# A change to a kernel

A Trainium2 kernel in raw Bass. Each change is traced through the code before it is run; then its result is given, and at the end why.

## The inputs

From the reference program:

~~~python
kernel_name = 'mk_adj_preln_d2_adj_r2_d2f1ac'
_drawn_inputs = setup_inputs
def setup_inputs(seed: int=0):
    np.random.seed(seed)
    _w = jnp.asarray
    def _rec_inputs():
        import jax
        import jax.numpy as jnp
        _gk = jax.random.key(seed)
        x = -0.000929 + 1 * jax.random.normal(jax.random.fold_in(_gk, 1), (8192, 128), jnp.float32)
        _a = jax.random.bernoulli(jax.random.fold_in(_gk, 2), 0.000976562, (8192, 8192))
        adj = _a.astype(jnp.int32)
        return (x, adj)
    x, adj = _rec_inputs()
    def _L0_gnn_setup():
        import jax, jax.numpy as jnp
        import numpy as np
        N = 4096
        D_IN = 128
        D_OUT = 128
        ALPHA = 0.2
        NEG = -9000000000000000.0
        key = jax.random.key(seed)
        k1, k2, k3, k4 = jax.random.split(key, 4)
        input = jax.random.normal(k1, (N, D_IN), dtype=jnp.float32)
        adj = jax.random.randint(k2, (N, N), 0, 2, dtype=jnp.int32)
        lim_w = 1.414 * np.sqrt(6.0 / (D_IN + D_OUT))
        W = jax.random.uniform(k3, (D_IN, D_OUT), jnp.float32, -lim_w, lim_w)
        lim_a = 1.414 * np.sqrt(6.0 / (2 * D_OUT + 1))
        a = jax.random.uniform(k4, (2 * D_OUT, 1), jnp.float32, -lim_a, lim_a)
        return {'input': input, 'adj': adj, 'W': W, 'a': a}
    _L0_gnn_all = _L0_gnn_setup()
    _L0_gnn_in = {k: v for k, v in _L0_gnn_all.items() if k in ('W', 'a')}
    del _L0_gnn_all
    def _L1_gnn_setup():
        import jax, jax.numpy as jnp
        import numpy as np
        N = 4096
        IN_F = 128
        OUT_F = 128
        ALPHA = 0.2
        NEG_INF = -9000000000000000.0
        key = jax.random.key(seed)
        k1, k2, k3, k4 = jax.random.split(key, 4)
        h = jax.random.normal(k1, (N, IN_F), dtype=jnp.float32)
        adj = jax.random.randint(k2, (N, N), 0, 2, dtype=jnp.int32)
        W = jax.random.normal(k3, (IN_F, OUT_F), dtype=jnp.float32) * (1.0 / np.sqrt(IN_F))
        limit = 1.414 * np.sqrt(6.0 / (2 * OUT_F + 1))
        a = jax.random.uniform(k4, (2 * OUT_F, 1), dtype=jnp.float32, minval=-limit, maxval=limit)
        return {'h': h, 'adj': adj, 'W': W, 'a': a}
    _L1_gnn_all = _L1_gnn_setup()
    _L1_gnn_in = {k: v for k, v in _L1_gnn_all.items() if k in ('W', 'a')}
    del _L1_gnn_all
    return {'x': x, 'adj': adj, 'L0_gnn_W': _L0_gnn_in['W'], 'L0_gnn_a': _L0_gnn_in['a'], 'L1_gnn_W': _L1_gnn_in['W'], 'L1_gnn_a': _L1_gnn_in['a']}
def setup_inputs(seed=0):
    import zlib
    import numpy as np
    out = dict(_drawn_inputs(seed))
    spreads = {}
    factors = {}
    for name, (base, spread) in spreads.items():
        noise = np.random.default_rng([zlib.crc32(name.encode()), seed]).standard_normal(out[name].shape)
        drawn = base * np.exp(spread * noise) if base else spread * noise
        out[name] = jnp.asarray(drawn.astype(out[name].dtype))
    for name, factor in factors.items():
        out[name] = (out[name] * factor).astype(out[name].dtype)
    return out
~~~

## The kernel

This version passes the check below. Parts that the changes do not touch are left out, as marked.

~~~python
from contextlib import ExitStack, contextmanager
import concourse.bass as bass
from concourse import mybir
P = 128
ALPHA = 0.2
NEG = -9000000000000000.0
EPS = 1e-5
ALU = mybir.AluOpType
ACT = mybir.ActivationFunctionType
F32 = mybir.dt.float32
BF16 = mybir.dt.bfloat16
I32 = mybir.dt.int32
U32 = mybir.dt.uint32
AX_X = mybir.AxisListType.X
D = 128
S2, S1 = D, D + 1
AUG = D + 2
ONE = D + 2
ROW = D + 4
CAND = 8
SLOTS = 32
DEG, OWN = SLOTS, SLOTS + 1
OWN_X = SLOTS + 4
OWN_S1 = OWN_X + D
REC = OWN_X + ROW
CW = 2048
BW = 512
BANKS = 2
W4 = 4
GROUPS = 4
LAG = 4
LOW = 256
def weights_stage(nc, const, W_dram, a_dram):
    L = len(W_dram)
    ident, waug = const["ident"], const["waug"]
    with ExitStack() as ctx:
# ... lines 37 to 43 left out
        turned = signal(nc, const, "w_turned")
        kept = signal(nc, const, "wt_kept")
        scored = signal(nc, const, "wa_scored")
        done = signal(nc, const, "waug_done")
# ... lines 48 to 55 left out
        def _(pool):
            nc.gpsimd.memset(ident[:], 0.0).then_inc(blank, 1)
            pool.wait_ge(blank, 1)
            nc.gpsimd.affine_select(out=ident[:], in_=ident[:], compare_op=ALU.not_equal, fill=1.0,
                                    base=0, pattern=[[-1, P]], channel_multiplier=1).then_inc(drawn, 1)
# ... lines 61 to 86 left out
def node_transform(nc, const, layer, x_dram, table, self_rows, s2_line, only_if=None):
    N = x_dram.shape[0]
    tag = "" if only_if is None else "again"
    Q = 4
    STEPS = N // (Q * P)
    x_v = x_dram.rearrange("(s q p) d -> s p q d", q=Q, p=P)
    t_v = table.rearrange("(s q p) d -> s p q d", q=Q, p=P)
    self_v = self_rows.rearrange("(s q p) d -> s p q d", q=Q, p=P)
    mean_wh = const["mean_wh"]
    ident, waug, eps = const["ident"], const["waug"], const["eps"]
    with ExitStack() as ctx:
        def sb(name, shape):
            return ctx.enter_context(nc.sbuf_tensor(f"{name}{tag}{layer}", shape, F32))
        def sem(name):
            return signal(nc, const, f"{name}{tag}{layer}")
        x_in = sb("x_in", [P, 2, Q, ROW])
# ... lines 103 to 112 left out
        ps_h = [ctx.enter_context(nc.psum_tensor(f"ps_h{b}_{tag}{layer}", [P, Q, P], F32)) for b in range(2)]
        ps_w = [ctx.enter_context(nc.psum_tensor(f"ps_w{b}_{tag}{layer}", [P, Q, 256], F32)) for b in range(2)]
        summed = sem("h_summed")
# ... lines 116 to 120 left out
        x_loaded = [sem(f"x_loaded{b}_") for b in range(2)]
# ... lines 122 to 125 left out
        stat = sem("stat")
        aggr = sem("aggr")
        rooted = sem("rooted")
        inverted = sem("inverted")
        normed = sem("normed")
        turned = sem("turned")
# ... lines 132 to 134 left out
        padded = sem("padded")
# ... lines 136 to 223 left out
def dense_attention(nc, const, layer, table, s2_line, adj, x_dram, dst, only_if=None):
    N = x_dram.shape[0]
    NB = N // P
    CW = 2048
    NCH = N // CW
# ... lines 229 to 232 left out
    ident = const["ident"]
    x_v = x_dram.rearrange("(t p) d -> t p d", p=P)
# ... lines 235 to 237 left out
    with ExitStack() as ctx:
        def sb(name, shape, dt=F32):
            return ctx.enter_context(nc.sbuf_tensor(f"{name}{layer}", shape, dt))
# ... lines 241 to 251 left out
        x_in = sb("d_x", [P, D])
        rden = sb("d_rden", [P, 1])
        o = sb("d_o", [P, D])
        low = sb("d_low", [P, D])
        ex = sb("d_ex", [P, D])
        res = sb("d_res", [P, D])
        fin = sb("d_fin", [P, D])
        ps_t = [ctx.enter_context(nc.psum_tensor(f"d_pst{b}_{layer}", [P, KQ, P], F32)) for b in range(2)]
        ps_o = ctx.enter_context(nc.psum_tensor(f"d_pso_{layer}", [P, ONE + 1], F32))
# ... lines 261 to 263 left out
        x_loaded = sem("d_x_loaded")
        x_free = sem("d_x_free")
        step = sem("d_step")
# ... lines 267 to 269 left out
        turned = sem("d_turned")
        kept = sem("d_kept")
        summed = sem("d_summed")
        o_step = sem("d_o_step")
        low_ready = sem("d_low_ready")
        ex_ready = sem("d_ex_ready")
        fin_ready = sem("d_fin_ready")
# ... lines 277 to 371 left out
def constants_stage(nc, const, N):
    NT = N // P
    GT = NT // GROUPS
    s = signals(nc, "const", ["c_blank", "c_drawn", "c_numbered", "c_moved"])
    blank, drawn, numbered, moved = s["c_blank"], s["c_drawn"], s["c_numbered"], s["c_moved"]
    col, lift, ones_bf, after = const["col"], const["lift"], const["ones_bf"], const["after"]
    with ExitStack() as ctx:
# ... lines 379 to 392 left out
        def _(pool):
# ... lines 394 to 396 left out
            nc.gpsimd.iota(col[0:1, :], [[0, N // LOW], [1, LOW]], base=0, channel_multiplier=0,
                           allow_small_or_imprecise_dtypes=True).then_inc(drawn, 1)
            nc.gpsimd.affine_select(out=lift[:], in_=lift[:], compare_op=ALU.not_equal, fill=float(N),
                                    base=0, pattern=[[-1, P]], channel_multiplier=1).then_inc(drawn, 1)
            nc.gpsimd.affine_select(out=after[:], in_=ones_bf[:], compare_op=ALU.is_ge, fill=0.0,
                                    base=0, pattern=[[-1, P]], channel_multiplier=1).then_inc(drawn, 1)
            nc.gpsimd.iota(const["falling"][:], [[-1, SLOTS]], base=SLOTS - 1, channel_multiplier=0,
                           allow_small_or_imprecise_dtypes=True).then_inc(drawn, 1)
            nc.gpsimd.iota(const["slot"][:], [[1, SLOTS]], base=0, channel_multiplier=0,
                           allow_small_or_imprecise_dtypes=True).then_inc(drawn, 1)
            nc.gpsimd.iota(const["first_row"][:], [[P, GT]], base=0, channel_multiplier=0,
                           allow_small_or_imprecise_dtypes=True).then_inc(drawn, 1)
        @block.sync
        def _(sp):
            sp.wait_ge(numbered, 1)
            sp.wait_ge(blank, 3)
            sp.dma_start(col[1:2, :], col_high[:]).then_inc(moved, 16)
            sp.wait_ge(moved, 16)
    finish(nc, s)
def pipeline_stage(nc, const, stage, x, adj, table, self_rows, records, out, scan=None, transform=False,
                   order=None, attend=None, lin=None, close=False):
    N = adj.shape[0]
    NT = N // P
    GT = NT // GROUPS
    NCH = N // CW
    BPC = CW // BW
    HPC = BPC // BANKS
    HALVES = N // BW // BANKS
    NBLK = N // BW
    ROUNDS = SLOTS // CAND
    OPS = 2 * ROUNDS + 1
# ... lines 428 to 433 stand in the diff
    A0, ASKIP = attend[1] if attend else (0, 0)
    AN = attend[2] if attend else 0
    M0, MSKIP = lin[0:2] if lin else (0, 0)
    MN = lin[2] if lin else 0
    ident, waug, eps, slot = const["ident"], const["waug"], const["eps"], const["slot"]
    mean_wh = const["mean_wh"]
    keys, crowded, cand = const["keys"], const["crowded"], const["cand"]
    rec, rec_all, near = const["rec"], const["rec_all"], const["near"]
    rec_f, all_f = rec[:].bitcast(F32), rec_all[:].bitcast(F32)
    count_of, head, taken_of = const["count_of"], const["head"], const["taken_of"]
    ps_keys, ps_o, ps_lin, ps_h = const["ps_keys"], const["ps_o"], const["ps_lin"], const["ps_h"]
    adj_in, edge, lin_rows = const["adj_in"], const["edge"], const["lin_rows"]
    mv_all, rstd_all, h_sums = const["mv_all"], const["rstd_all"], const["h_sums"]
    adj_v = adj.rearrange("(t p) (c w) -> t c p w", p=P, w=CW)
# ... lines 448 to 461 stand in the diff
        names += ["l_rooted", "l_inverted", "l_normed", "l_named", "l_turned", "l_relued", "l_multiplied", "l_ready"]
    if transform or close:
# ... lines 464 to 467 left out
    S = lambda n: s[n]
    with ExitStack() as ctx:
        def sb(name, shape, dt=F32):
            return ctx.enter_context(nc.sbuf_tensor(f"{name}_{stage}", shape, dt))
        if scan is not None:
            rest = sb("rest", [P, 2, NBLK * CAND])
            top = sb("top", [P, SLOTS])
        if transform:
            x_in = sb("x_in", [P, 2, Q, ROW])
# ... lines 477 to 483 left out
            x_v = x.rearrange("(s q p) d -> s p q d", q=Q, p=P)
            t_v = table[0].rearrange("(s q p) d -> s p q d", q=Q, p=P)
            self_v = self_rows.rearrange("(s q p) d -> s p q d", q=Q, p=P)
        if order is not None:
# ... lines 488 to 498 left out
        if attend:
            idx = [sb(f"idx{b}", [P, SLOTS], U32) for b in range(2)]
            taken = sb("taken", [1, NT])
            taken_sum = sb("taken_sum", [1, NT])
            pen = sb("pen", [P, SLOTS])
            alone = sb("alone", [P, 1])
            base = sb("base", [P, D])
            e = sb("e", [P, SLOTS])
            neg_max = sb("neg_max", [P, 1])
# ... lines 508 to 514 stand in the diff
            ex = sb("ex", [P, D])
# ... lines 516 to 521 stand in the diff
            std_all = sb("std_all", [P, MN])
            x_hat1 = sb("x_hat1", [P, 2, D])
            h_t1 = sb("h_t1", [P, D])
        if transform or close:
# ... lines 526 to 530 left out
        FIRST = max(2, LAG if order is not None else 0, ASKIP + 2 if attend else 0, MSKIP + 2 if lin else 0)
        LAST = min([STEPS] + [AN] * (attend is not None) + [MN] * (lin is not None)) - 2
        def steps(engine, body):
# ... lines 534 to 542 left out
            for i in range(hi, STEPS // 2):
                pair(i, 2 * i)
        def attends(at):
            return attend is not None and ASKIP <= at < AN
        def lins(at):
            return lin is not None and MSKIP <= at < MN
        @block.sync
        def _(sp):
            if order is not None:
                sp.dma_start(rec_f[:, :, OWN_X:REC], by_tile(self_rows)[:, order * GT:(order + 1) * GT, :]).then_inc(S("own_loaded"), 16)
            def near_is_there(step, b):
                got = sp.value_load(taken_of[0:1, bass.ds(step + A0, 1)], min_val=16, max_val=16 * SLOTS * NT)
                sp.wait_ge(S(f"gathered{b}"), got)
                sp.sem_inc(S("near_ready"), 1)
            def adj_chunks(step, chunks):
# ... lines 558 to 569 stand in the diff
                    return
                adj_chunks(step, range(NCH - 1))
# ... lines 572 to 579 stand in the diff
        @block.gpsimd
# ... lines 581 to 595 stand in the diff
                pool.wait_ge(S("own_loaded"), 16)
                pool.wait_ge(S("ids_drawn"), 1)
                for t in range(GT):
                    pool.indirect_dma_start(records, bass.IndirectOffsetOnAxis(ap=rank_i[:, t:t + 1], axis=0),
                                            rec[:, t, :], None, bounds_check=N - 1, oob_is_err=False).then_inc(S("rec_scattered"), 16)
            def load_records():
                pool.wait_ge(S("counts_ready"), 1)
                pool.wait_ge(S("rec_scattered"), 16 * GT)
                pool.dma_start(rec_all[:, order * GT:(order + 1) * GT, :],
                               by_tile(records)[:, order * GT:(order + 1) * GT, :]).then_inc(S("rec_loaded"), 16)
            def gather(step, i, b):
                here = step - ASKIP
                count = pool.value_load(count_of[0:1, bass.ds(step + A0, 1)], min_val=0, max_val=SLOTS)
                pool.wait_ge(S("idx_ready"), here + 1)
                pool.nop(nofuse=True)
                pool.wait_ge(S("parts_ready"), here + 1)
                pool.nop(nofuse=True)
                def one(k):
                    pool.indirect_dma_start(near[b][:, k, :], None, table[layer], bass.IndirectOffsetOnAxis(ap=idx[b][:, k:k + 1], axis=0),
                                            bounds_check=N - 1, oob_is_err=False).then_inc(S(f"gathered{b}"), 16)
                def slots_from(k):
                    with pool.If(count > k):
# ... lines 618 to 620 left out
                for k in range(W4):
                    one(k)
                yield
                slots_from(W4)
            def scatter(step, i, b, skip):
                here = step - skip
# ... lines 627 to 675 left out
        def _(dve):
# ... lines 677 to 679 left out
            def listing(n, step, b):
# ... lines 681 to 683 left out
                if n == 0:
                    dve.wait_ge(S("picked"), 2 + HALVES * step)
                    nc.vector.reduce_max(crowded[:, bass.ds(step, 1)], cand[:, b, :, CAND - 1], AX_X).then_inc(S("listed"), 1)
                elif n == OPS - 1:
                    dve.wait_ge(S("listed"), at)
                    nc.vector.tensor_copy(keys[:, bass.ds(step, 1), :].rearrange("p o k -> p (o k)"), top[:]).then_inc(S("listed"), 1)
# ... lines 690 to 698 left out
            def transforming(n, step, i, b):
                if n in (0, 1):
                    if n == 0:
                        dve.wait_ge(S(f"x_loaded{b}"), 16 * i + 16)
                    for q in (2 * n, 2 * n + 1):
                        nc.vector.bn_stats(stats[:, q, :], x_in[:, b, q, 0:D]).then_inc(S("stat"), 1)
                elif n in (2, 3):
                    dve.wait_ge(S("stat"), Q * step + 2 * (n - 1))
                    dve.nop(nofuse=True)
                    for q in (2 * n - 4, 2 * n - 3):
                        nc.vector.bn_aggr(mv[:, q, :], stats[:, q, :]).then_inc(S("aggr"), 1)
                elif n == 6:
                    dve.wait_ge(S("rooted"), step + 1)
                    nc.vector.reciprocal(rstd[:], std[:]).then_inc(S("inverted"), 1)
                elif n in (7, 8):
                    dve.wait_ge(S("inverted"), step + 1)
                    dve.wait_ge(S("turned"), step + 1)
                    for q in (2 * n - 14, 2 * n - 13):
                        op = nc.vector.tensor_scalar(x_hat[:, q, :], x_in[:, b, q, 0:D], mv[:, q, 0:1], rstd[:, q:q + 1],
# ... lines 718 to 724 stand in the diff
                a = step + A0
                deg = all_f[:, bass.ds(a, 1), DEG:DEG + 1].rearrange("p o d -> p (o d)")
                own_s1 = all_f[:, bass.ds(a, 1), OWN_S1:OWN_S1 + 1].rearrange("p o d -> p (o d)")
                own_x = all_f[:, bass.ds(a, 1), OWN_X:OWN_X + D].rearrange("p o d -> p (o d)")
                if n == 0:
                    dve.wait_ge(S("near_ready"), here + 1)
                    nc.vector.tensor_scalar(e[:], near[b][:, :, S2], own_s1, None, ALU.add).then_inc(S("step"), 1)
                    nc.vector.tensor_scalar(pen[:], slot[:], deg, BIG, ALU.is_lt, ALU.mult).then_inc(S("step"), 1)
                elif n == 1:
                    dve.wait_ge(S("step"), done + 1)
                    nc.vector.scalar_tensor_tensor(e[:], e[:], ALPHA, e[:], ALU.mult, ALU.max).then_inc(S("step"), 1)
                elif n == 2:
                    dve.wait_ge(S("step"), done + 3)
                    nc.vector.scalar_tensor_tensor(e[:], pen[:], NEG, e[:], ALU.add, ALU.min).then_inc(S("step"), 1)
                elif n == 3:
                    dve.wait_ge(S("step"), done + 4)
                    nc.vector.tensor_reduce(neg_max[:], e[:], AX_X, ALU.max, negate=True).then_inc(S("max_ready"), 1)
                elif n == 4:
                    nc.vector.tensor_scalar(alone[:], deg, 0.0, None, ALU.is_equal).then_inc(S("step"), 1)
                elif n == 5:
                    dve.wait_ge(S("exp_ready"), here + 1)
                    dve.wait_ge(S("step"), done + 5)
                    nc.vector.scalar_tensor_tensor(p[:], slot[:], deg, p_all[:], ALU.is_lt, ALU.mult, accum_out=den[:]).then_inc(S("p_ready"), 1)
                elif n == 6:
                    dve.wait_ge(S("p_ready"), here + 1)
# ... lines 750 to 782 stand in the diff
                nc.vector.tensor_copy(idx[b][:], rec_all[:].bitcast(U32)[:, bass.ds(step + A0, 1), 0:SLOTS].rearrange("p o k -> p (o k)")).then_inc(S("idx_ready"), 1)
# ... lines 784 to 790 stand in the diff
                    mean = mv_all[:, bass.ds(m, 1), 0:1].rearrange("p o d -> p (o d)")
                    nc.vector.tensor_copy(out_idx[:, b:b + 1], rec_all[:].bitcast(U32)[:, bass.ds(m, 1), OWN:OWN + 1].rearrange("p o d -> p (o d)")).then_inc(S("l_named"), 1)
                    nc.vector.tensor_scalar(x_hat1[:, b, :], own_x, mean, rstd_all[:, bass.ds(m, 1)], ALU.subtract, ALU.mult).then_inc(S("l_normed"), 1)
            def order_rows():
# ... lines 795 to 804 left out
                nc.vector.tensor_tensor(member[:], const["falling"][:].unsqueeze(2).to_broadcast([P, SLOTS, GT]),
                                        bounded[:].unsqueeze(1).to_broadcast([P, SLOTS, GT]), ALU.is_equal).then_inc(S("member_ready"), 1)
                link(nc.vector.scalar_tensor_tensor(far[:], valid[:], -FAR, got, ALU.mult, ALU.add))
                link(nc.vector.tensor_scalar(rec[:, :, 0:SLOTS], far[:], FAR - N, None, ALU.add))
# ... lines 809 to 811 left out
                link(nc.vector.tensor_tensor_scan(upto[:], one[:].to_broadcast([P, SLOTS * GT]), ps_lin[:, 1, :SLOTS * GT], 0.0, ALU.mult, ALU.add))
                link(nc.vector.tensor_tensor(upto_own[:], upto[:], ps_lin[:, 0, :SLOTS * GT], ALU.subtract))
                link(nc.vector.tensor_tensor(upto_own[:], upto_own[:], member[:].rearrange("p c t -> p (c t)"), ALU.mult))
                link(nc.vector.reduce_sum(rank[:], upto_own[:].rearrange("p (c t) -> p t c", t=GT), AX_X))
                nc.vector.tensor_scalar(rank_i[:], rank[:], float(order * GT * P), None, ALU.add).then_inc(S("ranked"), 1)
                link(nc.vector.tensor_tensor(above[:], upto[0:1, :].rearrange("p (c t) -> p t c", t=GT)[:, GT - 1:GT, 0:SLOTS - 1].to_broadcast([1, GT, SLOTS - 1]),
                                             const["first_row"][:].unsqueeze(2).to_broadcast([1, GT, SLOTS - 1]), ALU.is_gt))
                mine = head[0:1, order * GT:(order + 1) * GT]
                link(nc.vector.reduce_sum(mine, above[:], AX_X))
                link(nc.vector.tensor_scalar(mine, mine, float(W4), None, ALU.max))
                link(nc.vector.tensor_copy(count_of[0:1, order * GT:(order + 1) * GT], mine))
                dve.sem_inc(S("counts_ready"), 1)
# ... lines 824 to 827 left out
            def take():
# ... lines 829 to 833 left out
                for b in range(2):
                    nc.vector.tensor_tensor_scan(taken_sum[0:1, b:n:2], const["one"][0:1, :].to_broadcast([1, n // 2]),
                                                 taken[0:1, b:n:2], 0.0, ALU.mult, ALU.add).then_inc(ts, 1)
                dve.wait_ge(ts, 3)
                nc.vector.tensor_copy(taken_of[0:1, lo:hi], taken_sum[0:1, 0:n]).then_inc(S("taken_ready"), 1)
            if transform:
                nc.vector.memset(rows[:], 1.0).then_inc(S("padded"), 1)
                nc.vector.memset(x_in[:, :, :, D:ROW], 0.0).then_inc(S("padded"), 1)
            if attend and not ASKIP:
                for b in range(2):
                    indices(b, b, None)
            if order is not None:
                order_rows()
            if attend:
                take()
            if lin:
                dve.wait_ge(S("l_rooted"), 1)
                nc.vector.reciprocal(rstd_all[:, M0 + MSKIP:M0 + MN], std_all[:, MSKIP:MN]).then_inc(S("l_inverted"), 1)
                dve.wait_ge(S("l_inverted"), 1)
            def body(step, i, b, at):
                for n in range(17):
                    if scan is not None and n < NBLK:
                        if n % BANKS == 0:
                            h = n // BANKS
                            dve.wait_ge(S("keyed"), HALVES * step + h + 1)
# ... lines 859 to 861 left out
                            op.then_inc(S("picked"), 1)
                    if scan is not None and n < OPS:
# ... lines 864 to 869 stand in the diff
                        indices(step + 2, b, at)
# ... lines 871 to 876 stand in the diff
            if transform or close:
                dve.wait_ge(S("relued" if transform else "l_relued"), GT if transform else MN - MSKIP + 1)
                width = GT if transform else NT
# ... lines 880 to 883 left out
                nc.vector.tensor_scalar(mean_wh[:], ps_o[:, 0:D], 1.0 / N, None, ALU.mult).then_inc(S("mean_ready"), 1)
            if close:
                nc.vector.reduce_max(flag[:], const["over"][:], AX_X).then_inc(S("flagged"), 1)
                dve.wait_ge(S("flags_summed"), 1)
# ... lines 888 to 893 stand in the diff
                act.sem_inc(S("edge_ready"), NCH)
            def sign(step, c):
                act.wait_ge(S(f"adj_loaded{c}"), 16 * step + 16)
                nc.scalar.activation(edge[:, c, :], adj_in[:, c, :], ACT.Sign).then_inc(S("edge_ready"), 1)
# ... lines 898 to 908 stand in the diff
                        act.wait_ge(S("keyed"), HALVES * step + HPC * (c + 1))
                        sign(step + 1, c)
                here = step - ASKIP
                there = step - MSKIP
                a, m = step + A0, step + M0
                if attends(at):
                    act.wait_ge(S("max_ready"), here + 1)
                    nc.scalar.activation(p_all[:], e[:], ACT.Exp, bias=neg_max[:, 0:1]).then_inc(S("exp_ready"), 1)
                if transform:
                    act.wait_ge(S("aggr"), Q * step + Q)
# ... lines 919 to 924 stand in the diff
                    def weigh(k):
                        for j in range(k, k + W4):
                            nc.scalar.activation(parts[:, j, :], near[b][:, j, 0:D], ACT.Copy, scale=p[:, j:j + 1])
                        if k + W4 < SLOTS:
                            with act.If(count > k + W4):
# ... lines 930 to 947 stand in the diff
                if NCH > 3:
                    next_sign(3)
                if lins(at):
                    act.wait_ge(S("l_multiplied"), there + 2)
                    act.wait_ge(S("out_free"), there + 1)
                    nc.scalar.activation(lin_rows[:, b, 0:AUG], ps_lin[:, 1, 0:AUG], ACT.Copy).then_inc(S("l_ready"), 1)
                    nc.scalar.activation(all_f[:, bass.ds(m, 1), OWN_S1:OWN_S1 + 1].rearrange("p o d -> p (o d)"),
                                         ps_lin[:, 1, S1:S1 + 1], ACT.Copy).then_inc(S("l_ready"), 1)
                if transform:
                    wide = ps_lin[:].rearrange("p a (h w) -> p (a h) w", w=256)
                    act.wait_ge(S("multiplied"), step + 1)
                    act.wait_ge(S("row_free"), step + 1)
# ... lines 960 to 965 stand in the diff
                flat = member[:].rearrange("p c t -> p (c t)")
                pe.wait_ge(S("member_ready"), 1)
# ... lines 968 to 976 stand in the diff
                pe.sem_inc(S("turned"), 1)
            if lin:
# ... lines 979 to 989 stand in the diff
                        pe.wait_ge(S("picked"), HALVES * step + h + 1)
                        for w in range(BANKS):
# ... lines 992 to 994 left out
                        if h % HPC == 0:
                            pe.wait_ge(S("edge_ready"), NCH + NCH * step + c + 1)
# ... lines 997 to 1001 left out
                    if transform and h == 5 * HALVES // 8:
                        pe.wait_ge(S("normed"), step + 1)
# ... lines 1004 to 1021 stand in the diff
                if transform:
                    pe.wait_ge(S("relued"), step + 1)
                    wide = ps_lin[:].rearrange("p a (h w) -> p (a h) w", w=256)
                    for q in range(Q):
                        op = nc.tensor.matmul(wide[:, q, 0:AUG], h_t[:, q, :], waug[:, 0, :], start=True, stop=True)
                    op.then_inc(S("multiplied"), 1)
                if lins(at):
# ... lines 1029 to 1034 stand in the diff
            if close:
                pe.wait_ge(S("flagged"), 1)
                nc.tensor.matmul(ps_h[0:1, 0:1], flag[:], const["one"][:], start=True, stop=True).then_inc(S("flags_summed"), 1)
    finish(nc, s)
def gat_kernel(nc, x, adj, W0, a0, W1, a1, out):
    N = x.shape[0]
    NT = N // P
    GT = NT // GROUPS
# ... lines 1043 to 1047 left out
    with ExitStack() as ctx:
        def sb(name, shape, dt=F32):
            return ctx.enter_context(nc.sbuf_tensor(name, shape, dt))
        const = {
            "ident": sb("ident", [P, P]),
            "waug": sb("waug", [P, 2, AUG]),
            "eps": sb("eps", [P, 1]),
            "mean_wh": sb("mean_wh", [P, D]),
# ... lines 1056 to 1060 left out
        with ExitStack() as fast:
            def fb(name, shape, dt=F32):
                const[name] = fast.enter_context(nc.sbuf_tensor(name, shape, dt))
            def bank(name, shape):
                return fast.enter_context(nc.psum_tensor(name, shape, F32))
# ... lines 1066 to 1096 left out
            for g in range(1, GROUPS):
                first = (g - 1) * GT - LAG
                stage(f"s{g}", scan=g, order=g - 1,
                      attend=(0, (first, LAG if g == 1 else 0), GT),
# ... lines 1101 to 1129 left out
~~~

## The check

Each version is built for the chip and then run in the instruction-level simulator with its race detector on. The run must end, and the outputs must be finite and agree with the reference within bounds. A version can fail by a data race, a semaphore race, a deadlock, NaN or inf, wrong values, a read of memory that it has not written, or a refusal by the build. The simulator fills memory that was never written with NaN and refuses most reads of bytes that still belong to an earlier tile. The race detector takes semaphore waits and drains, with what follows from them, as order. Queue order serves between TensorE's matmuls and transposes, except in the row-tile case below; on another engine it does not order a compute instruction's write after an earlier compute instruction's read, whatever the distance. It also counts as data races, when nothing orders them, two engines on one PSUM bank and 32-partition quadrant, reads included; two matmuls from different row tiles of one tiling mode into one bank and quadrant; and two Pool instructions in which different Q7 cores both read or both write the same 16 partitions, the cores being counted from each operand's start partition. A wait on an engine's compute instruction covers its earlier compute instructions. Most reads of SBUF or PSUM bytes last written under another tensor's name are refused, padding included.

## Change 1, to the kernel above

~~~diff
--- before.py
+++ after.py
@@ -428,6 +428,7 @@
     BIG = -2.0 * NEG
     FAR = float(1 << 20)
     Q = 4
+    TURNS = 4
     STEPS = max(c for c in (GT if scan is not None or transform else 0,
                             attend[2] if attend else 0, lin[2] if lin else 0))
     layer = attend[0] if attend else 0
@@ -448,14 +449,14 @@
     by_tile = lambda ap: ap.rearrange("(t p) d -> p t d", p=P)
     names = ([f"adj_loaded{c}" for c in range(NCH)] + ["edge_ready", "keyed", "picked", "listed"] if scan is not None else [])
     if transform:
-        names += ["x_loaded0", "x_loaded1", "padded", "x_free", "stat", "aggr", "rooted", "inverted", "normed", "turned",
+        names += ["x_loaded0", "x_loaded1", "padded", "stat", "aggr", "rooted", "inverted", "normed", "turned",
                   "relued", "multiplied", "row_ready", "row_free", "stored0", "stored1"]
     if order is not None:
         names += ["own_loaded", "ids_drawn", "o_step", "member_ready", "counted", "ranked", "rec_scattered",
                   "rec_loaded", "counts_ready"]
     if attend:
         names += ["gathered0", "gathered1", "near_ready", "idx_ready", "step", "max_ready", "exp_ready", "p_ready",
-                  "parts_ready", "summed", "o_ready", "low_ready", "ex_ready", "fin_ready", "taken_ready", "taken_step"]
+                  "parts_ready", "summed", "o_ready", "low_ready", "ex_ready", "fin_ready", "fin_step", "taken_ready", "taken_step"]
     if lin or (attend and layer == 1):
         names += ["out_scattered0", "out_scattered1", "out_free"]
     if lin:
@@ -508,7 +509,7 @@
             p_all = sb("p_all", [P, SLOTS])
             p = sb("p", [P, SLOTS])
             den = sb("den", [P, 1])
-            rden = sb("rden", [P, 1])
+            rden = sb("rden", [P, 2])
             parts = sb("parts", [P, SLOTS, D])
             o = sb("o", [P, D])
             low = sb("low", [P, D])
@@ -516,6 +517,7 @@
             res = sb("res", [P, D])
             fin = sb("fin", [P, 2, D])
             st = sb("st", [P, 6])
+            mv1 = sb("mv1", [P, 2])
         if lin or attend:
             out_idx = sb("out_idx", [P, 2], U32)
         if lin:
@@ -558,12 +560,9 @@
                 for c in chunks:
                     sp.wait_ge(S("edge_ready"), NCH * step + c + 1)
                     sp.dma_start(adj_in[:, c, :], adj_v[bass.ds(step + scan * GT, 1), c].rearrange("o p w -> (o p) w")).then_inc(S(f"adj_loaded{c}"), 16)
-            if transform:
-                sp.wait_ge(S("padded"), 2)
             def body(step, i, b, at):
-                if transform:
-                    sp.wait_ge(S("x_free"), step + 1)
-                    sp.dma_start(x_in[:, b, :, 0:D], x_v[bass.ds(step, 1)].rearrange("o p q d -> (o p) q d")).then_inc(S(f"x_loaded{b}"), 16)
+                if attends(at) and at == ASKIP:
+                    sp.wait_ge(S("taken_ready"), 1)
                 if scan is None:
                     if attends(at):
                         near_is_there(step, b)
@@ -572,8 +571,6 @@
                 if attends(at - 1):
                     near_is_there(step - 1, 1 - b)
                 adj_chunks(step, range(NCH - 1, NCH))
-            if attend:
-                sp.wait_ge(S("taken_ready"), 1)
             steps(sp, body)
             if scan is not None and attend:
                 near_is_there(STEPS - 1, 1)
@@ -581,15 +578,19 @@
         def _(pool):
             if transform:
                 pool.wait_ge(S("padded"), 2)
-                pool.sem_inc(S("x_free"), 2)
                 pool.sem_inc(S("row_free"), 2)
+                def load_x(step, b):
+                    pool.dma_start(x_in[:, b, :, 0:D], x_v[bass.ds(step, 1)].rearrange("o p q d -> (o p) q d")).then_inc(S(f"x_loaded{b}"), 16)
+                for b in range(2):
+                    load_x(b, b)
                 def body(step, i, b, at):
                     pool.wait_ge(S("row_ready"), 2 * step + 2)
                     pool.dma_start(t_v[bass.ds(step, 1)].rearrange("o p q d -> (o p) q d"), rows[:, b]).then_inc(S(f"stored{b}"), 16)
                     pool.dma_start(self_v[bass.ds(step, 1)].rearrange("o p q d -> (o p) q d"), x_in[:, b]).then_inc(S(f"stored{b}"), 16)
                     pool.wait_ge(S(f"stored{b}"), 32 * i + 32)
-                    pool.sem_inc(S("x_free"), 1)
                     pool.sem_inc(S("row_free"), 1)
+                    if at + 2 < GT:
+                        load_x(step + 2, b)
                 steps(pool, body)
             def order_records():
                 pool.wait_ge(S("ranked"), 1)
@@ -718,7 +719,8 @@
                                                      ALU.subtract, ALU.mult)
                     if n == 8:
                         op.then_inc(S("normed"), 1)
-            OWN_STEPS = 10 if layer == 0 else 8
+            OWN_STEPS = 7
+            FIN_STEPS = 4 if layer == 0 else 1
             def attending(n, step, i, b, at):
                 here = step - ASKIP
                 done = OWN_STEPS * here
@@ -750,33 +752,41 @@
                     nc.vector.tensor_scalar(den[:], den[:], alone[:, 0:1], None, ALU.add).then_inc(S("step"), 1)
                 elif n == 7:
                     dve.wait_ge(S("step"), done + 6)
-                    nc.vector.reciprocal(rden[:], den[:]).then_inc(S("step"), 1)
+                    nc.vector.reciprocal(rden[:, b:b + 1], den[:]).then_inc(S("step"), 1)
                 elif n == 10:
                     if at + 2 < AN:
                         indices(step + 2, b, at)
-                elif n == 12:
+            def finishing(n, step, b):
+                here = step - ASKIP
+                done = FIN_STEPS * here
+                a = step + A0
+                own_x = all_f[:, bass.ds(a, 1), OWN_X:OWN_X + D].rearrange("p o d -> p (o d)")
+                if n == 8:
                     dve.wait_ge(S("summed"), here + 2)
-                    dve.wait_ge(S("step"), done + 7)
-                    nc.vector.tensor_scalar(o[:], ps_o[:, 0:D], rden[:, 0:1], None, ALU.mult).then_inc(S("o_ready"), 1)
-                elif n == 13:
+                    dve.wait_ge(S("step"), OWN_STEPS * (here + 1))
+                    nc.vector.tensor_scalar(o[:], ps_o[:, 0:D], rden[:, b:b + 1], None, ALU.mult).then_inc(S("o_ready"), 1)
+                elif n == 9:
                     dve.wait_ge(S("o_ready"), here + 2)
                     if layer == 1:
                         dve.wait_ge(S("out_free"), here + 1)
                         nc.vector.tensor_copy(out_idx[:, b:b + 1], rec_all[:].bitcast(U32)[:, bass.ds(a, 1), OWN:OWN + 1].rearrange("p o d -> p (o d)")).then_inc(S("fin_ready"), 1)
-                    nc.vector.scalar_tensor_tensor(res[:], o[:], 0.0, own_x, ALU.max, ALU.add).then_inc(S("step"), 1)
-                elif n == 14:
+                    nc.vector.scalar_tensor_tensor(res[:], o[:], 0.0, own_x, ALU.max, ALU.add).then_inc(S("fin_step"), 1)
+                elif n == 12:
                     dve.wait_ge(S("ex_ready"), here + 1)
-                    dve.wait_ge(S("step"), done + 8)
+                    dve.wait_ge(S("fin_step"), done + 1)
                     dst = fin[:, b, :] if layer == 1 else own_x
                     nc.vector.scalar_tensor_tensor(dst, ex[:], -1.0, res[:], ALU.add, ALU.add).then_inc(S("fin_ready"), 1)
-                elif n == 15 and layer == 0:
+                elif n == 13 and layer == 0:
                     dve.wait_ge(S("fin_ready"), here + 1)
                     dve.nop(nofuse=True)
-                    nc.vector.bn_stats(st[:], own_x).then_inc(S("step"), 1)
-                elif n == 16 and layer == 0:
-                    dve.wait_ge(S("step"), done + 9)
+                    nc.vector.bn_stats(st[:], own_x).then_inc(S("fin_step"), 1)
+                elif n == 14 and layer == 0:
+                    dve.wait_ge(S("fin_step"), done + 2)
                     dve.nop(nofuse=True)
-                    nc.vector.bn_aggr(mv_all[:, bass.ds(a, 1), :].rearrange("p o d -> p (o d)"), st[:]).then_inc(S("step"), 1)
+                    nc.vector.bn_aggr(mv1[:], st[:]).then_inc(S("fin_step"), 1)
+                elif n == 15 and layer == 0:
+                    dve.wait_ge(S("fin_step"), done + 3)
+                    nc.vector.tensor_copy(mv_all[:, bass.ds(a, 1), :].rearrange("p o d -> p (o d)"), mv1[:]).then_inc(S("fin_step"), 1)
             def indices(step, b, at):
                 if order is not None and at is not None and at + 2 == LAG:
                     dve.wait_ge(S("rec_loaded"), 16)
@@ -784,7 +794,7 @@
             def normalizing(n, step, b):
                 here = step - MSKIP
                 m = step + M0
-                if n == 8:
+                if n == 1:
                     dve.wait_ge(S("l_turned"), here + 1)
                     dve.wait_ge(S("out_free"), here + 1)
                     own_x = all_f[:, bass.ds(m, 1), OWN_X:OWN_X + D].rearrange("p o d -> p (o d)")
@@ -864,6 +874,8 @@
                         listing(n, step, 1 - b)
                     if transform:
                         transforming(n, step, i, b)
+                    if attends(at - 1):
+                        finishing(n, step - 1, 1 - b)
                     if attends(at):
                         attending(n, step, i, b, at)
                     elif n == 10 and attend and ASKIP <= at + 2 < AN:
@@ -871,6 +883,9 @@
                     if lins(at):
                         normalizing(n, step, b)
             steps(dve, body)
+            if attends(STEPS - 1):
+                for n in range(8, 16):
+                    finishing(n, STEPS - 1, 1)
             if scan is not None:
                 for n in range(OPS):
                     listing(n, STEPS, 1)
@@ -888,6 +903,8 @@
                 nc.vector.tensor_copy(const["overflow"][:], ps_h[0:1, 0:1]).then_inc(S("overflow_ready"), 1)
         @block.scalar
         def _(act):
+            if attend:
+                act.sem_inc(S("parts_ready"), 2)
             if lin:
                 nc.scalar.activation(std_all[:, MSKIP:MN], mv_all[:, M0 + MSKIP:M0 + MN, 1], ACT.Sqrt, bias=eps[:, 0:1]).then_inc(S("l_rooted"), 1)
             if scan is not None:
@@ -898,11 +915,11 @@
             if scan is not None:
                 for c in range(NCH):
                     sign(0, c)
-            if attend:
-                act.wait_ge(S("taken_ready"), 1)
-                if order is not None:
-                    act.wait_ge(S("counts_ready"), 1)
-                act.sem_inc(S("parts_ready"), 2)
+            def grow(here):
+                act.wait_ge(S("o_ready"), here + 2)
+                nc.scalar.activation(low[:], o[:], ACT.Relu, scale=-1.0).then_inc(S("low_ready"), 1)
+                act.wait_ge(S("low_ready"), here + 1)
+                nc.scalar.activation(ex[:], low[:], ACT.Exp, scale=-1.0).then_inc(S("ex_ready"), 1)
             def body(step, i, b, at):
                 def next_sign(c):
                     if scan is not None and at + 1 < GT:
@@ -919,6 +936,8 @@
                     nc.scalar.activation(std[:], mv[:, :, 1], ACT.Sqrt, bias=eps[:, 0:1]).then_inc(S("rooted"), 1)
                 next_sign(0)
                 if attends(at):
+                    if order is not None and at == LAG:
+                        act.wait_ge(S("counts_ready"), 1)
                     count = act.value_load(count_of[0:1, bass.ds(a, 1)], min_val=0, max_val=SLOTS)
                     act.wait_ge(S("p_ready"), here + 1)
                     act.wait_ge(S("summed"), here + 1)
@@ -930,18 +949,15 @@
                                 weigh(k + W4)
                     weigh(0)
                     nc.scalar.activation(base[:], mean_wh[:], ACT.Copy, scale=alone[:, 0:1]).then_inc(S("parts_ready"), 1)
+                if attends(at - 1):
+                    grow(here - 1)
                 next_sign(1)
-                if attends(at):
-                    act.wait_ge(S("o_ready"), here + 2)
-                    nc.scalar.activation(low[:], o[:], ACT.Relu, scale=-1.0).then_inc(S("low_ready"), 1)
-                    act.wait_ge(S("low_ready"), here + 1)
-                    nc.scalar.activation(ex[:], low[:], ACT.Exp, scale=-1.0).then_inc(S("ex_ready"), 1)
-                if NCH > 2:
-                    next_sign(2)
                 if lins(at):
                     act.wait_ge(S("l_turned"), there + 3)
                     act.wait_ge(S("l_multiplied"), there + 1)
                     nc.scalar.activation(h_t1[:], ps_lin[:, 0, 0:D], ACT.Relu, accum_out=h_sums[:, bass.ds(m, 1)]).then_inc(S("l_relued"), 1)
+                if NCH > 2:
+                    next_sign(2)
                 if transform:
                     act.wait_ge(S("turned"), step + 2)
                     nc.scalar.activation(h_t[:], ps_h[:].rearrange("p (q n) -> p q n", q=Q), ACT.Relu, accum_out=h_sums[:, bass.ds(step, 1)]).then_inc(S("relued"), 1)
@@ -960,6 +976,8 @@
                     nc.scalar.activation(rows[:, b, :, 0:AUG], wide[:, :, 0:AUG], ACT.Copy).then_inc(S("row_ready"), 1)
                     nc.scalar.activation(x_in[:, b, :, D:D + 1], wide[:, :, S1:S1 + 1], ACT.Copy).then_inc(S("row_ready"), 1)
             steps(act, body)
+            if attends(STEPS - 1):
+                grow(STEPS - 1 - ASKIP)
         @block.tensor
         def _(pe):
             if order is not None:
@@ -968,9 +986,6 @@
                 nc.tensor.matmul(ps_lin[:, 0, :SLOTS * GT], const["after"][:], flat, start=True, stop=True)
                 nc.tensor.matmul(ps_lin[:, 1, :SLOTS * GT], const["ones_bf"][:], flat, start=True, stop=True).then_inc(S("counted"), 1)
             if attend:
-                pe.wait_ge(S("taken_ready"), 1)
-                if order is not None:
-                    pe.wait_ge(S("counts_ready"), 1)
                 pe.sem_inc(S("summed"), 1)
                 pe.sem_inc(S("o_ready"), 1)
             if transform:
@@ -979,11 +994,31 @@
                 pe.sem_inc(S("l_turned"), 2)
                 pe.sem_inc(S("l_multiplied"), 1)
                 pe.sem_inc(S("l_relued"), 1)
+            def count_at(step, at):
+                if order is not None and at == LAG:
+                    pe.wait_ge(S("counts_ready"), 1)
+                return pe.value_load(count_of[0:1, bass.ds(step + A0, 1)], min_val=0, max_val=SLOTS)
+            def add(turn, count, here):
+                def group(k, end):
+                    for j in range(k, k + W4):
+                        nc.tensor.matmul(ps_o[:, 0:D], ident[:], parts[:, j, :], start=j == 0, stop=False)
+                    if k + W4 < end:
+                        with pe.If(count > k + W4):
+                            group(k + W4, end)
+                if turn == 0:
+                    pe.wait_ge(S("parts_ready"), here + 3)
+                    pe.wait_ge(S("o_ready"), here + 1)
+                    group(0, W4)
+                else:
+                    with pe.If(count > turn * W4):
+                        group(turn * W4, SLOTS if turn == TURNS - 1 else (turn + 1) * W4)
+                if turn == TURNS - 1:
+                    nc.tensor.matmul(ps_o[:, 0:D], ident[:], base[:], start=False, stop=True).then_inc(S("summed"), 1)
             def body(step, i, b, at):
                 here = step - ASKIP
                 there = step - MSKIP
-                if attends(at):
-                    count = pe.value_load(count_of[0:1, bass.ds(step + A0, 1)], min_val=0, max_val=SLOTS)
+                if attends(at - 1):
+                    count = count_at(step - 1, at - 1)
                 for h in range(HALVES):
                     c = h // HPC
                     if scan is not None:
@@ -1004,18 +1039,9 @@
                         for q in range(Q):
                             op = nc.tensor.transpose(ps_h[:, q * P:(q + 1) * P], x_hat[:, q, :], ident[:])
                         op.then_inc(S("turned"), 1)
-                    if attends(at) and h == 5 * HALVES // 8:
-                        pe.wait_ge(S("parts_ready"), here + 3)
-                        pe.wait_ge(S("o_ready"), here + 1)
-                        def add(k):
-                            for j in range(k, k + W4):
-                                nc.tensor.matmul(ps_o[:, 0:D], ident[:], parts[:, j, :], start=j == 0, stop=False)
-                            if k + W4 < SLOTS:
-                                with pe.If(count > k + W4):
-                                    add(k + W4)
-                        add(0)
-                        nc.tensor.matmul(ps_o[:, 0:D], ident[:], base[:], start=False, stop=True).then_inc(S("summed"), 1)
-                    if lins(at) and h == 6 * HALVES // 8:
+                    if attends(at - 1) and h < TURNS:
+                        add(h, count, here - 1)
+                    if lins(at) and h == HALVES // 2:
                         pe.wait_ge(S("l_normed"), there + 1)
                         pe.wait_ge(S("l_relued"), there + 1)
                         nc.tensor.transpose(ps_lin[:, 0, 0:D], x_hat1[:, b, :], ident[:]).then_inc(S("l_turned"), 1)
@@ -1029,6 +1055,10 @@
                     pe.wait_ge(S("l_relued"), there + 2)
                     nc.tensor.matmul(ps_lin[:, 1, 0:AUG], h_t1[:], waug[:, 1, :], start=True, stop=True).then_inc(S("l_multiplied"), 1)
             steps(pe, body)
+            if attends(STEPS - 1):
+                count = count_at(STEPS - 1, STEPS - 1)
+                for turn in range(TURNS):
+                    add(turn, count, STEPS - 1 - ASKIP)
             if transform or close:
                 pe.wait_ge(S("h_widened"), 1)
                 nc.tensor.matmul(ps_o[:, 0:D], h_sum_wide[:], waug[:, 0 if transform else 1, 0:D], start=True, stop=True).then_inc(S("averaged"), 1)
~~~

### Trace

1. Hunks in order.
- `TURNS = 4`.
- Semaphore `x_free` goes; `fin_step` comes.
- `rden` grows to `[P, 2]`; `mv1` `[P, 2]` is new.
- SP loses the x loads and their `padded` wait; its `taken_ready` wait moves to `at == ASKIP`.
- Pool gains `load_x` into `x_in[:, b]`.
- DVE: `OWN_STEPS = 7` and `FIN_STEPS` 4 or 1. The o/res/fin/statistics work becomes `finishing(n, step - 1, 1 - b)`, with a tail after `steps`.
- `normalizing` moves from n 8 to n 1.
- ACT: `parts_ready` is primed at once. `grow(here - 1)` follows `base`. The lin ReLU goes before `next_sign(2)`. A `counts_ready` wait sits at `at == LAG`, and there is a tail `grow`.
- PE: the sum over `parts` is cut into four turns one step later, `count_at` is new, the lin transpose moves to `h == HALVES // 2`, and a tail is added.

2. Sizes. N = 8192 gives NT 64, GT 16, NCH 4, NBLK 16, HALVES 8, HPC 2. SBUF growth is 4 + 8 bytes per partition, so no sum is needed.

3. x loads. Can `load_x(step + 2, b)` overwrite `x_in[:, b]` while it is still in use? Pool waits `row_ready` 2*step+2 (ACT's last write into `x_in`, which follows PE's multiply and DVE's normalise through `multiplied`), then `stored{b}` 32*i+32. The loads for b = 0 and 1 are issued after `padded` 2. `x_loaded{b}` reaches 16*i+16 once per load, and the next load of that buffer is ordered after its consumer. The chain holds.

4. Count of `step`. Increments per attended step come at n 0 (two), 1, 2, 4, 6, 7: seven, equal to `OWN_STEPS`. Waits done+1, +3, +4, +5, +6 fit. `finishing` at n 8 waits 7*(here+1). During step here+1 DVE has already issued all seven of the next set, but a >= wait is still met by the old ones in order. `fin_step` in layer 0: res 1, bn_stats 2, bn_aggr 3, copy 4, against waits done+1, +2, +3. Layer 1: one only, wait done+1. These fit.

5. `ps_o`. Turn 0 waits `parts_ready` here+3 and `o_ready` here+1. `parts_ready` starts at 2 and base(here) makes it here+3. `o_ready` starts at 1 and the o of here-1 makes it here+1. The matmul with `base` closes with `summed` here+2, which n 8 waits for. Within a group only `j == 0` has start. No other printed matmul targets `ps_o` between the turns; the scan lines are left out in part.

6. `parts` and `base`. ACT rewrites them at here after `summed` here+1, i.e. after the sum of here-1. Ordered. `rden[:, b]` is written at n 7 of here and rewritten at here+2, with the read at n 8 of here+1. DVE has waited `o_ready` for that read by then, at n 9. Ordered.

7. Could the delayed sum deadlock? Take a middle scan step s. ACT issues Exp, `next_sign(0)` (keyed half 1), then waits `p_ready` (DVE n 5) and `summed` (PE turn 3 at h 3). PE at h 2 needs sign(s, 1), which ACT issued in step s-1. DVE n 4 needs keyed of half 2. `grow` needs `o_ready` from n 8, whose keyed of half 4 needs sign(s, 2), also from s-1. n 12 needs `ex_ready`, and PE h 6 uses sign(s, 3) from s-1. Lin: n 1 normalises, and PE transposes at h 4. No cycle appears.

8. `o`, `ex`, `res`. o(here) is rewritten at n 8 after DVE waited `ex_ready` of here-1 at n 12 of the step before; ACT's read of `o` precedes that Exp. `ex` is rewritten by ACT after `o_ready` of the new o, which DVE issued after reading the old ex. But is the n 12 read complete then? A wait on an engine's compute instruction covers its earlier compute instructions. Ordered.

9. `alone`. DVE writes it at n 4: `nc.vector.tensor_scalar(alone[:], deg, 0.0, ...)`, with no wait of its own. ACT reads it late, in `nc.scalar.activation(base[:], mean_wh[:], ACT.Copy, scale=alone[:, 0:1])`. Formerly DVE in the same step waited for `summed` here+2 at n 12, which stood behind `base`, and for `ex_ready` at n 14. Both waits have moved to the next step, at n 8 and n 12. What now orders alone(here+1) after base(here)?
- Scan stages: n 4 has the wait `keyed` HALVES*step+3. PE's half 2 waited `edge_ready` for chunk 1 of this step. ACT issued that as `next_sign(1)` in the previous step, after `base`. Ordered.
- No scan, here >= 1: n 12 of step here waits `ex_ready` of here-1, and `grow(here - 1)` stands behind base(here) on ACT. Ordered.
- No scan, here = 0: `attends(at - 1)` is false, so neither `finishing` nor `grow` runs.

10. That last case by hand, at the start of an attend-only stage with ASKIP 0. DVE step 0: `near_ready` 1, e, pen, neg_max, alone, `exp_ready` 1, p, den, rden, indices(2). The last ACT event awaited is Exp 0, before `weigh(0)` and `base`. DVE step 1: `near_ready` 2, then `step` 8, 10 and 11, neg_max, and at n 4 the write to `alone`. Does `near_ready` 2 carry anything from ACT? SP waits `gathered1`; Pool's gather(1) waits `idx_ready` 2 and `parts_ready` 2, and the latter is met by `act.sem_inc(S("parts_ready"), 2)` at the start. Nothing comes from base(0). `exp_ready` 2, which would cover it, is waited only at n 5, after the write. So ACT's read of `alone` for step 0 and DVE's write for step 1 are unordered.

11. Does such a stage run? The printed scan stages take g in `range(1, GROUPS)` with order g-1, so the last group's and layer 1's attention fall outside them. Those calls are among the omitted lines, but the code keeps a branch `if scan is None: if attends(at): near_is_there(step, b)`. Layer 1 gathers from a complete table, so no lin work should stand beside it. Even if lin stood there, `l_turned` starts at 2, so `normalizing` at step 1 waits for nothing new.

12. `p`, `e` and `neg_max` for the same boundary: p(1) is written after `exp_ready` 2, which lies behind weigh(0). e(1) and neg_max(1) follow `exp_ready` 1. Only `alone` is exposed.

13. `counts_ready`: ACT waits at `at == LAG`, and PE waits when `at - 1 == LAG`. Earlier rows belong to a finished stage. The `steps` body is omitted in part, but a repeated >= wait does no harm. `mv1` is written before its copy.

14. Weighing: the counts and the deadlock paths hold. The one open pair is `alone` at the first two attended tiles of a stage without scan, and it is unordered on every schedule. The forecast is a data race reported there; values would probably be right otherwise.

Verdict before the run: it fails with a data race (chance of passing: 14 in 100).

### Result

The version failed with a data race.

~~~text
RaceCondition: Single-core race (core 0)
WRITE(alone_drain) without proper synchronization with prior op READ(alone_drain) which is Activation instruction #1049, but this WRITE is only synchronized with Activation instructions through #1040.
Prior Instruction I-20930 : ACT Activation out=[dt.float32@base_drain_set:[[128, 128], [1, 128]]] in=[dt.float32@mean_wh_set:[[128, 128], [1, 128]], 0, dt.float32@alone_drain_set:[[1, 128], [1, 1]], 0] func=ActivationFunctionType.Copy  update:S[parts_ready_drain]++1
Current Instruction I-20267 : DVE TensorScalarPtr out=[dt.float32@alone_drain_set:[[1, 128], [1, 1]]] in=[dt.float32@rec_all_set+7592:[[10752, 128], [1, 1]], 0] op0=AluOpType.is_equal reverse0=False op1=AluOpType.bypass reverse1=False apply_transpose=False is_tensor_scalar_addr=False is_scalar_tensor_tensor=False is_tensor_tensor_scan=False negate_second_output=False  update:S[step_drain]++1
~~~

## Trying a fix

Step 10 found this fault: `alone_drain` is written by DVE I-20267 while `base` I-20930 reads it as Activation #1049, and DVE has synchronised only through #1040. Offset 7592 is 45*168+32, the degree of row 45. The repair here orders each `alone` write after the preceding `base`.

~~~diff
--- before.py
+++ after.py
@@ -743,4 +743,5 @@
                     nc.vector.tensor_reduce(neg_max[:], e[:], AX_X, ALU.max, negate=True).then_inc(S("max_ready"), 1)
                 elif n == 4:
+                    dve.wait_ge(S("parts_ready"), here + 2)
                     nc.vector.tensor_scalar(alone[:], deg, 0.0, None, ALU.is_equal).then_inc(S("step"), 1)
                 elif n == 5:
~~~

`parts_ready` starts at 2 and each `base` adds one, so `here + 2` counts exactly the preceding `base`; the first tile passes on the priming. All increments come from ACT in order. That `base` needs `p_ready` and an older sum, neither waiting on this write, so no cycle appears. The scan stages already had this order. The remaining risk is a hidden fault after the drain stage, likely in layer 1's left-out scatter. Chance of passing: 84 in 100.

The patched version passed the check.

The run confirms that waiting on `parts_ready` here+2 closes the race and brings no deadlock in the simulator; the patched version was not run on a chip. The patch cures the fault. It gives up only the chance to write `alone` before the preceding `base` ends. The try's "row 45" is tile 45, since `all_f[:, bass.ds(a, 1), DEG:DEG + 1]` indexes tiles. The doubt over `scatter` guessed at left-out lines, and no fault showed there.

## Why change 1 failed

The deciding rule is the check's write-after-read rule: a write on one engine needs a wait behind an earlier read on another engine. Before the change, n 12 of the same step waited `summed` here+2, which stood behind `base`. The engines run independently (the Trainium skill's big-picture page), so a chip could scale `base` by the next tile's flag.

The trace in hindsight. The forecast was right, by the right cause. Step 10 decided it, after step 9 had isolated the boundary where `finishing` and `grow` do not run. Step 11 rested on left-out stage calls; the message names an attending stage `drain`, and since step 9 finds the scan stages ordered, `drain` must be one without scan. Its remark on layer 1 and lin remains a guess. The pass of the patched version supports the closings in steps 3 to 8, for the checker only.

To carry over. When consumer work is delayed one step in a software pipeline, list every operand that the removed same-step waits also protected, and trace the first two trips of a stage where the delayed part is skipped and primed semaphores still satisfy waits.
